# A change to a kernel

A Trainium2 kernel in Tile. Each change is traced through the code before it is run; then its result is given, and at the end why.

## The inputs

The reference program's inputs, by name, type and shape:

~~~text
L0_attn_a_x: float32 [4, 512, 128]
L0_attn_a_W: float32 [400, 128]
L0_attn_b_Wi: float32 [128, 128]
L0_attn_b_Wf: float32 [128, 128]
L0_attn_b_Wg: float32 [128, 128]
L0_attn_b_conv_i: float32 [128, 4]
L0_attn_b_conv_f: float32 [128, 4]
L0_attn_b_g_norm_weight: float32 [128]
L0_attn_b_Wo: float32 [128, 128]
L0_ffn_gate_w: float32 [8, 128]
L0_ffn_expert_bias: float32 [8]
L0_ffn_w1: float32 [8, 128, 352]
L0_ffn_w2: float32 [8, 352, 128]
L0_ffn_w3: float32 [8, 128, 352]
~~~

## The kernel

This version passes the check below.

~~~python
from contextlib import ExitStack
import concourse.bass as bass
import concourse.tile as tile
from concourse import mybir
from concourse.masks import make_identity
from concourse._compat import with_exitstack
FP = mybir.dt.float32
BF = mybir.dt.bfloat16
I32 = mybir.dt.int32
AF = mybir.ActivationFunctionType
ALU = mybir.AluOpType
AX = mybir.AxisListType
PSUM = bass.MemoryType.PSUM
P = 128
LN_EPS = 1e-5
ATT_EPS = 1e-7
RMS_EPS = 1e-5
NEG = -30000.0
LOW = -3.0e38
@with_exitstack
def kernel_body(
    ctx: ExitStack,
    tc: tile.TileContext,
    x: bass.AP,
    W: bass.AP,
    Wi: bass.AP,
    Wf: bass.AP,
    Wg: bass.AP,
    conv_i: bass.AP,
    conv_f: bass.AP,
    g_norm: bass.AP,
    Wo: bass.AP,
    gate_w: bass.AP,
    expert_bias: bass.AP,
    w1: bass.AP,
    w2: bass.AP,
    w3: bass.AP,
    out: bass.AP,
):
    nc = tc.nc
    B, T, C = x.shape
    NB = T // P
    NH = W.shape[0] - 3 * C
    HS = C // NH
    HV = HS + 1
    NG = NH // 4
    NE, _, HID = w1.shape
    CK = conv_i.shape[1]
    FCH = [(f, min(P, HID - f)) for f in range(0, HID, P)]
    assert T == 4 * P and C == P and HS == 8
    const = ctx.enter_context(tc.tile_pool(name="const", bufs=1))
    resid = ctx.enter_context(tc.tile_pool(name="resid", bufs=2 * B))
    lnp = ctx.enter_context(tc.tile_pool(name="ln", bufs=2))
    xs = []
    for b in range(B):
        xb = resid.tile([P, NB, C], FP, tag="x", name=f"x0_{b}")
        nc.sync.dma_start(out=xb, in_=x[b].rearrange("(n p) c -> p n c", p=P))
        xs.append(xb)
    wnat = const.tile([P, 2 * NG + 2, C], FP, tag="wnat", name="wnat")
    nc.vector.memset(wnat, 0.0)
    for qk in range(2):
        rows = W[qk * C : (qk + 1) * C, :].rearrange("(g j d) c -> j d g c", j=4, d=HS)
        for j in range(4):
            nc.scalar.dma_start(
                out=wnat[32 * j : 32 * j + HS, qk * NG : (qk + 1) * NG, :], in_=rows[j]
            )
    nc.scalar.dma_start(out=wnat[:, 2 * NG, :], in_=W[2 * C : 3 * C, :])
    nc.scalar.dma_start(out=wnat[:NH, 2 * NG + 1, :], in_=W[3 * C : 3 * C + NH, :])
    gnat = const.tile([NE, C], FP, tag="gnat", name="gnat")
    nc.scalar.dma_start(out=gnat, in_=gate_w)
    bias8 = const.tile([P, NE], FP, tag="bias8", name="bias8")
    nc.scalar.dma_start(out=bias8, in_=expert_bias.partition_broadcast(P))
    w1s = const.tile([P, NE, HID], FP, tag="w1s", name="w1s")
    w3s = const.tile([P, NE, HID], FP, tag="w3s", name="w3s")
    w2s = const.tile([P, NE, len(FCH), C], FP, tag="w2s", name="w2s")
    nc.sync.dma_start(out=w1s, in_=w1.rearrange("e c f -> c e f"))
    nc.sync.dma_start(out=w3s, in_=w3.rearrange("e c f -> c e f"))
    for k, (f0, fn) in enumerate(FCH):
        nc.sync.dma_start(
            out=w2s[:fn, :, k, :], in_=w2[:, f0 : f0 + fn, :].rearrange("e f c -> f e c")
        )
    hw = const.tile([P, 4, C], FP, tag="hw", name="hw")
    for k, w in enumerate((Wi, Wf, Wg, Wo)):
        nc.sync.dma_start(out=hw[:, k, :], in_=w)
    cw = const.tile([P, 2, CK], FP, tag="cw", name="cw")
    nc.sync.dma_start(out=cw[:, 0, :], in_=conv_i)
    nc.sync.dma_start(out=cw[:, 1, :], in_=conv_f)
    gn = const.tile([P, 1], FP, tag="gn", name="gn")
    nc.sync.dma_start(out=gn, in_=g_norm.unsqueeze(1))
    ident = const.tile([P, P], FP, tag="ident", name="ident")
    make_identity(nc, ident)
    ones = const.tile([P, P], FP, tag="ones", name="ones")
    nc.gpsimd.memset(ones, 1.0)
    upto = const.tile([P, P], FP, tag="upto", name="upto")
    nc.gpsimd.affine_select(
        out=upto, in_=ones, pattern=[[1, P]], compare_op=ALU.is_ge, fill=0.0,
        base=0, channel_multiplier=-1,
    )
    after = const.tile([P, P], FP, tag="after", name="after")
    nc.gpsimd.affine_select(
        out=after, in_=ones, pattern=[[-1, P]], compare_op=ALU.is_gt, fill=0.0,
        base=0, channel_multiplier=1,
    )
    negm = const.tile([P, P], FP, tag="negm", name="negm")
    nc.vector.tensor_scalar(negm, upto, -NEG, NEG, ALU.mult, ALU.add)
    negm4 = const.tile([P, 4, P], BF, tag="negm4", name="negm4")
    nc.vector.tensor_copy(negm4, negm.unsqueeze(1).to_broadcast([P, 4, P]))
    identb = const.tile([P, P], BF, tag="identb", name="identb")
    nc.vector.tensor_copy(identb, ident)
    eps = const.tile([P, 1], FP, tag="eps", name="eps")
    nc.vector.memset(eps, LN_EPS)
    reps = const.tile([P, 1], FP, tag="reps", name="reps")
    nc.vector.memset(reps, RMS_EPS)
    aeps = const.tile([P, 1], FP, tag="aeps", name="aeps")
    nc.vector.memset(aeps, ATT_EPS)
    eidx = const.tile([P, NE], FP, tag="eidx", name="eidx")
    for e in range(NE):
        nc.gpsimd.memset(eidx[:, e : e + 1], float(e - NE))
    def center(xb, ss, nm):
        sm = lnp.tile([P, NB], FP, tag="ln_sm", name=f"sm_{nm}")
        nc.vector.tensor_reduce(sm, xb, AX.X, ALU.add)
        nc.vector.tensor_scalar_mul(sm, sm, 1.0 / C)
        xc = lnp.tile([P, NB, C], FP, tag="ln_xc", name=f"xc_{nm}", bufs=B)
        nc.vector.tensor_tensor(
            xc, xb, sm.unsqueeze(2).to_broadcast([P, NB, C]), ALU.subtract
        )
        sq = lnp.tile([P, NB, C], FP, tag="ln_sq", name=f"sq_{nm}")
        nc.scalar.activation(sq, xc, AF.Square)
        nc.vector.tensor_reduce(ss, sq, AX.X, ALU.add)
        return xc
    def inv_std(ss, n, nm):
        nc.scalar.activation(ss, ss, AF.Sqrt, bias=eps, scale=1.0 / C)
        nc.vector.reciprocal(ss, ss)
    def scaled(xc, rs, nm):
        xn = lnp.tile([P, NB, C], FP, tag="ln_xn", name=f"xn_{nm}")
        nc.vector.tensor_tensor(
            xn, xc, rs.unsqueeze(2).to_broadcast([P, NB, C]), ALU.mult
        )
        return xn
    def transposed(pool, tag, dst, xn, nm):
        ps = pool.tile([P, NB, C], FP, tag=tag, name=f"ps_{nm}")
        for n in range(NB):
            nc.tensor.transpose(ps[:, n, :], xn[:, n, :], ident)
        nc.scalar.copy(dst, ps.rearrange("p n c -> p (n c)"))
    def attention():
        ctx_a = ExitStack()
        ap1 = ctx_a.enter_context(tc.tile_pool(name="a1", bufs=1))
        ap2 = ctx_a.enter_context(tc.tile_pool(name="a2", bufs=2))
        ap3 = ctx_a.enter_context(tc.tile_pool(name="a3", bufs=3))
        ps_m = ctx_a.enter_context(tc.tile_pool(name="pa_m", bufs=2, space=PSUM))
        ps_s = ctx_a.enter_context(tc.tile_pool(name="pa_s", bufs=2, space=PSUM))
        ps_o = ctx_a.enter_context(tc.tile_pool(name="pa_o", bufs=1, space=PSUM))
        wT = ap1.tile([P, 2 * NG + 2, P], FP, tag="wT", name="wT")
        for k0 in range(0, 2 * NG + 2, 4):
            kn = min(4, 2 * NG + 2 - k0)
            pw = ps_m.tile([P, 4, P], FP, tag="m", name=f"pw_{k0}")
            for k in range(kn):
                nc.tensor.transpose(pw[:, k, :], wnat[:, k0 + k, :], ident)
            nc.vector.tensor_copy(wT[:, k0 : k0 + kn, :], pw[:, :kn, :])
        od = ps_o.tile([P, T], FP, tag="od", name="od")
        oo = ps_o.tile([P, (NB - 1) * P], FP, tag="oo", name="oo")
        nc.vector.memset(od, 0.0)
        nc.vector.memset(oo, 0.0)
        ss = ap1.tile([P, B, NB], FP, tag="ss", name="ss_a")
        xcs = [center(xs[b], ss[:, b, :], f"a{b}") for b in range(B)]
        inv_std(ss, B * NB, "a")
        xnT = []
        pr = ps_m.tile([P, B * NB, NH], FP, tag="m", name="pr")
        for b in range(B):
            xn = scaled(xcs[b], ss[:, b, :], f"a{b}")
            t = ap1.tile([P, T], FP, tag=f"xnT{b}", name=f"xnT_{b}")
            transposed(ps_s, "s", t, xn, f"a{b}")
            xnT.append(t)
            for n in range(NB):
                nc.tensor.matmul(
                    pr[:, b * NB + n, :], t[:, n * P : (n + 1) * P],
                    wT[:, 2 * NG + 1, :NH], start=True, stop=True,
                )
        lg = ap1.tile([P, B * NB, NH], FP, tag="lg", name="lg")
        rneg = ap1.tile([P, B * NB, NH], FP, tag="rneg", name="rneg")
        nc.vector.tensor_scalar(lg, pr, 0.0, None, ALU.min)
        nc.vector.scalar_tensor_tensor(rneg, lg, 2.0, pr, ALU.mult, ALU.subtract)
        nc.scalar.activation(rneg, rneg, AF.Exp)
        nc.scalar.activation(rneg, rneg, AF.Ln, bias=ones[:, 0:1])
        nc.vector.tensor_tensor(lg, lg, rneg, ALU.subtract)
        pairs = [(i, j) for i in range(1, NB) for j in range(i)]
        def per_batch(b):
            v = ap2.tile([P, NB, NH, HV], FP, tag="v", name=f"v_{b}")
            o = ap2.tile([P, len(pairs), NH, HV], FP, tag="vo", name=f"vo_{b}")
            nc.gpsimd.memset(v[:, :, :, HS:HV], 1.0)
            pv = ps_m.tile([P, NB, C], FP, tag="m", name=f"pv_{b}")
            for n in range(NB):
                nc.tensor.matmul(
                    pv[:, n, :], xnT[b][:, n * P : (n + 1) * P], wT[:, 2 * NG, :],
                    start=True, stop=True,
                )
            nc.scalar.copy(
                v.rearrange("p n h w -> p (n h) w")[:, :, 0:HS],
                pv.rearrange("p n (h d) -> p (n h) d", d=HS),
            )
            pe = ps_m.tile([P, NB - 1 + len(pairs), NH], FP, tag="m", name=f"pe_{b}")
            for i in range(1, NB):
                nc.tensor.matmul(
                    pe[:, i - 1, :], upto, lg[:, b * NB + i, :], start=True, stop=True
                )
            for k, (i, j) in enumerate(pairs):
                for m in range(j, i):
                    nc.tensor.matmul(
                        pe[:, NB - 1 + k, :], after if m == j else ones,
                        lg[:, b * NB + m, :], start=(m == j), stop=(m == i - 1),
                    )
            ab = ap2.tile([P, NB - 1 + len(pairs), NH], FP, tag="ab", name=f"ab_{b}")
            nc.scalar.activation(ab, pe, AF.Exp)
            for k, (i, j) in enumerate(pairs):
                nc.gpsimd.tensor_tensor(
                    o[:, k, :, :], v[:, j, :, :],
                    ab[:, NB - 1 + k, :].unsqueeze(2).to_broadcast([P, NH, HV]), ALU.mult,
                )
            yb = ap2.tile([P, NB, NH, HV], FP, tag="yb", name=f"yb_{b}")
            return v, o, ab, yb
        def absolute(dst, src):
            nc.vector.tensor_scalar(
                dst.bitcast(I32), src.bitcast(I32), 0x7FFFFFFF, None, ALU.bitwise_and
            )
        SLOT = (0, 0, 2, 1)
        def front(b, g):
            qk = []
            for w in range(2):
                pq = ps_m.tile([P, T], FP, tag="m", name=f"pq_{b}_{g}_{w}")
                nc.tensor.matmul(pq, wT[:, w * NG + g, :], xnT[b], start=True, stop=True)
                t = ap3.tile([P, T], FP, tag=f"qk{w}", name=f"qk_{b}_{g}_{w}")
                if w == 0:
                    nc.scalar.copy(t, pq)
                else:
                    nc.vector.tensor_copy(t, pq)
                qk.append(t)
            qT, kT = qk
            ea = ap2.tile([P, 4, P], FP, tag="ea", name=f"ea_{b}_{g}")
            eb = ap2.tile([P, 4, NB - 1, P], FP, tag="eb", name=f"eb_{b}_{g}")
            for i in range(NB):
                lm = ap3.tile([P, 4, P], FP, tag="lm", name=f"lm_{b}_{g}_{i}")
                nc.gpsimd.tensor_tensor(
                    lm, upto.unsqueeze(1).to_broadcast([P, 4, P]),
                    lg[:, b * NB + i, 4 * g : 4 * g + 4].unsqueeze(2).to_broadcast([P, 4, P]),
                    ALU.mult,
                )
                pd = ps_m.tile([P, 4, P], FP, tag="m", name=f"pd_{b}_{g}_{i}")
                nc.tensor.matmul(pd, after, lm, start=True, stop=False)
                nc.tensor.matmul(pd, identb, negm4, start=False, stop=True)
                nc.scalar.activation(ea if i == 0 else eb[:, :, SLOT[i], :], pd, AF.Exp)
            pas, pbs = [], []
            for pp in range(2):
                sa = ps_s.tile([P, 2, T], FP, tag="s", name=f"sa_{b}_{g}_{pp}")
                for u in range(2):
                    r = slice(32 * (2 * pp + u), 32 * (2 * pp + u) + HS)
                    nc.tensor.matmul(sa[:, u, :], kT[r, 0:P], qT[r, :], start=True, stop=True)
                pa = ap2.tile([P, 2, T], FP, tag=f"pa{pp}", name=f"pa_{b}_{g}_{pp}")
                absolute(pa, sa)
                nc.scalar.activation(pa, pa, AF.Square, bias=aeps)
                nc.gpsimd.tensor_tensor(
                    pa[:, :, 0:P], pa[:, :, 0:P], ea[:, 2 * pp : 2 * pp + 2, :], ALU.mult
                )
                pas.append(pa)
                for u in range(2):
                    hh = 2 * pp + u
                    r = slice(32 * hh, 32 * hh + HS)
                    sb = ps_s.tile([P, 2, T], FP, tag="s", name=f"sb_{b}_{g}_{hh}")
                    for bank, c0, s, t0, t1 in (
                        (0, 0, 1, 2, 4), (0, 256, 1, 1, 2), (1, 0, 3, 3, 4), (1, 128, 2, 2, 4),
                    ):
                        nc.tensor.matmul(
                            sb[:, bank, c0 : c0 + (t1 - t0) * P], kT[r, s * P : (s + 1) * P],
                            qT[r, t0 * P : t1 * P], start=True, stop=True,
                        )
                    pb = ap2.tile([P, 2, 384], FP, tag=f"pb{hh}", name=f"pb_{b}_{g}_{hh}")
                    absolute(pb, sb[:, :, 0:384])
                    nc.scalar.activation(pb, pb, AF.Square, bias=aeps)
                    diag = pb.rearrange("p a c -> p (a c)")[:, 256:640]
                    nc.gpsimd.tensor_tensor(
                        diag, diag, eb[:, hh, :, :].rearrange("p i t -> p (i t)"), ALU.mult
                    )
                    pbs.append(pb.rearrange("p a c -> p (a c)"))
            return pas, pbs
        PCOL = {(1, 1): 256, (2, 1): 0, (3, 1): 128, (2, 2): 512, (3, 2): 640, (3, 3): 384}
        def back(b, g, v, o, ab, yb, pas, pbs):
            for hh in range(4):
                h = 4 * g + hh
                rows = slice(32 * hh, 32 * hh + HV)
                def p_of(i, j):
                    if j == 0:
                        return pas[hh // 2][:, hh % 2, i * P : (i + 1) * P]
                    return pbs[hh][:, PCOL[i, j] : PCOL[i, j] + P]
                for i in range(NB):
                    cols = slice(i * P, (i + 1) * P)
                    nc.tensor.matmul(
                        od[rows, cols], v[:, i, h, :], p_of(i, i), start=True, stop=True
                    )
                for i in range(1, NB):
                    cols = slice((i - 1) * P, i * P)
                    for j in range(i):
                        nc.tensor.matmul(
                            oo[rows, cols], o[:, pairs.index((i, j)), h, :], p_of(i, j),
                            start=(j == 0), stop=(j == i - 1),
                        )
            ods = ap2.tile([P, T], FP, tag="ods", name=f"ods_{b}_{g}")
            nc.scalar.copy(ods, od)
            oos = ap2.tile([P, (NB - 1) * P], FP, tag="oos", name=f"oos_{b}_{g}")
            nc.vector.tensor_copy(oos, oo)
            to = ps_m.tile([P, NB - 1, 4, 32], FP, tag="m", name=f"to_{b}_{g}")
            for i in range(NB - 1):
                nc.tensor.transpose(
                    to[:, i, :, :].rearrange("p h w -> p (h w)"),
                    oos[:, i * P : (i + 1) * P], ident,
                )
            yo = ap2.tile([P, NB - 1, 4, HV], FP, tag="yo", name=f"yo_{b}_{g}")
            nc.vector.tensor_tensor(
                yo, to[:, :, :, 0:HV],
                ab[:, 0 : NB - 1, 4 * g : 4 * g + 4].unsqueeze(3).to_broadcast(
                    [P, NB - 1, 4, HV]
                ),
                ALU.mult,
            )
            td = ps_m.tile([P, NB, 4, 32], FP, tag="m", name=f"td_{b}_{g}")
            for i in range(NB):
                nc.tensor.transpose(
                    td[:, i, :, :].rearrange("p h w -> p (h w)"),
                    ods[:, i * P : (i + 1) * P], ident,
                )
            hs = slice(4 * g, 4 * g + 4)
            nc.vector.tensor_copy(yb[:, 0, hs, :], td[:, 0, :, 0:HV])
            nc.vector.tensor_tensor(yb[:, 1:, hs, :], td[:, 1:, :, 0:HV], yo, ALU.add)
        def finish(b, yb):
            rc = ap2.tile([P, NB * NH], FP, tag="rc", name=f"rc_{b}")
            y = yb.rearrange("p n h w -> p (n h) w")
            nc.vector.reciprocal(rc, y[:, :, HS])
            ym = ap2.tile([P, NB * NH, HS], FP, tag="ym", name=f"ym_{b}")
            nc.vector.tensor_tensor(
                ym, y[:, :, 0:HS], rc.unsqueeze(2).to_broadcast([P, NB * NH, HS]), ALU.mult
            )
            xb = resid.tile([P, NB, C], FP, tag="x", name=f"x1_{b}")
            nc.vector.tensor_tensor(
                xb.rearrange("p n (h d) -> p (n h) d", d=HS),
                xs[b].rearrange("p n (h d) -> p (n h) d", d=HS), ym, ALU.add,
            )
            xs[b] = xb
        pending = None
        def flush():
            b, g, made, pa, pb = pending
            back(b, g, *made, pa, pb)
            if g == NG - 1:
                finish(b, made[-1])
        for b in range(B):
            made = per_batch(b)
            for g in range(NG):
                pa, pb = front(b, g)
                if pending is not None:
                    flush()
                pending = (b, g, made, pa, pb)
        flush()
        ctx_a.close()
    def ffn(gen, store):
        ctx_f = ExitStack()
        fp1 = ctx_f.enter_context(tc.tile_pool(name=f"f1_{gen}", bufs=1))
        fp2 = ctx_f.enter_context(tc.tile_pool(name=f"f2_{gen}", bufs=2))
        fp3 = ctx_f.enter_context(tc.tile_pool(name=f"f3_{gen}", bufs=3))
        ps_m = ctx_f.enter_context(tc.tile_pool(name=f"pf_m{gen}", bufs=2, space=PSUM))
        ps_a = ctx_f.enter_context(tc.tile_pool(name=f"pf_a{gen}", bufs=2, space=PSUM))
        ps_o = ctx_f.enter_context(tc.tile_pool(name=f"pf_o{gen}", bufs=2, space=PSUM))
        gT = fp1.tile([P, NE], FP, tag="gT", name=f"gT_{gen}")
        pg = ps_m.tile([P, NE], FP, tag="m", name=f"pg_{gen}")
        nc.tensor.transpose(pg, gnat, ident[:NE, :NE])
        nc.vector.tensor_copy(gT, pg)
        def prep(b):
            nm = f"{gen}_{b}"
            ss = fp2.tile([P, NB], FP, tag="ss", name=f"ss_{nm}")
            xc = center(xs[b], ss, nm)
            inv_std(ss, NB, nm)
            xn = scaled(xc, ss, nm)
            xnT = fp2.tile([P, T], FP, tag="xnT", name=f"xnT_{nm}")
            transposed(ps_m, "m", xnT, xn, nm)
            pl = ps_m.tile([P, NB, NE], FP, tag="m", name=f"pl_{nm}")
            for n in range(NB):
                nc.tensor.matmul(
                    pl[:, n, :], xnT[:, n * P : (n + 1) * P], gT, start=True, stop=True
                )
            def small(tag):
                return fp2.tile([P, NB, NE], FP, tag=tag, name=f"{tag}_{nm}")
            def col(tag):
                return fp2.tile([P, NB], FP, tag=tag, name=f"{tag}_{nm}")
            def wide(c):
                return c.unsqueeze(2).to_broadcast([P, NB, NE])
            sc, key, hot1, hot2, tmp = (small(t) for t in ("sc", "key", "hot1", "hot2", "tmp"))
            mx = col("mx")
            nc.vector.tensor_reduce(mx, pl, AX.X, ALU.max)
            nc.vector.tensor_tensor(sc, pl, wide(mx), ALU.subtract)
            nc.scalar.activation(sc, sc, AF.Exp)
            nc.vector.tensor_reduce(mx, sc, AX.X, ALU.add)
            nc.vector.reciprocal(mx, mx)
            nc.vector.tensor_tensor(sc, sc, wide(mx), ALU.mult)
            nc.vector.tensor_tensor(
                key, sc, bias8.unsqueeze(1).to_broadcast([P, NB, NE]), ALU.add
            )
            ids = eidx.unsqueeze(1).to_broadcast([P, NB, NE])
            best = col("best")
            for k, hot in enumerate((hot1, hot2)):
                if k:
                    nc.vector.scalar_tensor_tensor(key, hot1, LOW, key, ALU.mult, ALU.add)
                nc.vector.tensor_reduce(best, key, AX.X, ALU.max)
                nc.vector.tensor_tensor(tmp, key, wide(best), ALU.is_equal)
                nc.vector.tensor_tensor(tmp, tmp, ids, ALU.mult)
                nc.vector.tensor_reduce(best, tmp, AX.X, ALU.min)
                nc.vector.tensor_tensor(hot, wide(best), ids, ALU.is_equal)
            nc.vector.tensor_tensor(hot1, hot1, hot2, ALU.add)
            nc.vector.tensor_tensor(sc, sc, hot1, ALU.mult)
            xsT = fp2.tile([P, NE, T], FP, tag="xsT", name=f"xsT_{nm}")
            for n in range(NB):
                dg = fp2.tile([P, NE, P], FP, tag="dg", name=f"dg_{nm}_{n}")
                nc.gpsimd.tensor_tensor(
                    dg, ident.unsqueeze(1).to_broadcast([P, NE, P]),
                    sc[:, n, :].unsqueeze(2).to_broadcast([P, NE, P]), ALU.mult,
                )
                for q in range(0, NE, 4):
                    px = ps_m.tile([P, 4, P], FP, tag="m", name=f"px_{nm}_{n}_{q}")
                    nc.tensor.matmul(px, xn[:, n, :], dg[:, q : q + 4, :], start=True, stop=True)
                    nc.vector.tensor_copy(xsT[:, q : q + 4, n * P : (n + 1) * P], px)
            return xsT
        def experts(b, xsT):
            nm = f"{gen}_{b}"
            po = ps_o.tile([P, T], FP, tag="o", name=f"po_{nm}")
            last = NE * len(FCH) - 1
            waiting = []
            def second():
                u, e, k, fn, h = waiting.pop(0)
                nc.tensor.matmul(
                    po, w2s[:fn, e, k, :], h[:fn, :], start=(u == 0), stop=(u == last)
                )
            for e in range(NE):
                for k, (f0, fn) in enumerate(FCH):
                    u = e * len(FCH) + k
                    a1 = ps_a.tile([P, T], FP, tag="a1", name=f"a1_{nm}_{u}")
                    nc.tensor.matmul(
                        a1[:fn, :], w1s[:, e, f0 : f0 + fn], xsT[:, e, :], start=True, stop=True
                    )
                    a3 = ps_a.tile([P, T], FP, tag="a3", name=f"a3_{nm}_{u}")
                    nc.tensor.matmul(
                        a3[:fn, :], w3s[:, e, f0 : f0 + fn], xsT[:, e, :], start=True, stop=True
                    )
                    sl = fp3.tile([P, T], FP, tag="sl", name=f"sl_{nm}_{u}")
                    nc.scalar.activation(sl[:fn, :], a1[:fn, :], AF.Silu)
                    h = fp3.tile([P, T], FP, tag="h", name=f"h_{nm}_{u}")
                    nc.vector.tensor_tensor(h[:fn, :], sl[:fn, :], a3[:fn, :], ALU.mult)
                    waiting.append((u, e, k, fn, h))
                    if len(waiting) > 1:
                        second()
            second()
            ot = fp2.tile([P, T], FP, tag="ot", name=f"ot_{nm}")
            nc.scalar.copy(ot, po)
            pt = ps_m.tile([P, NB, C], FP, tag="m", name=f"pt_{nm}")
            for n in range(NB):
                nc.tensor.transpose(pt[:, n, :], ot[:, n * P : (n + 1) * P], ident)
            xb = resid.tile([P, NB, C], FP, tag="x", name=f"xf_{nm}")
            nc.vector.tensor_tensor(xb, xs[b], pt, ALU.add)
            xs[b] = xb
            if store:
                nc.sync.dma_start(out=out[b].rearrange("(n p) c -> p n c", p=P), in_=xb)
        ready = [prep(0)]
        for b in range(B):
            if b + 1 < B:
                ready.append(prep(b + 1))
            experts(b, ready[b])
        ctx_f.close()
    def hgrn():
        ctx_h = ExitStack()
        hp1 = ctx_h.enter_context(tc.tile_pool(name="h1", bufs=1))
        hp2 = ctx_h.enter_context(tc.tile_pool(name="h2", bufs=2))
        hpB = ctx_h.enter_context(tc.tile_pool(name="hB", bufs=B))
        ps_t = ctx_h.enter_context(tc.tile_pool(name="ph_t", bufs=2, space=PSUM))
        ps_p = ctx_h.enter_context(tc.tile_pool(name="ph_p", bufs=3, space=PSUM))
        ps_y = ctx_h.enter_context(tc.tile_pool(name="ph_y", bufs=1, space=PSUM))
        ss = hp1.tile([P, B, NB], FP, tag="ss", name="ss_h")
        xcs = [center(xs[b], ss[:, b, :], f"h{b}") for b in range(B)]
        inv_std(ss, B * NB, "h")
        pss = ps_y.tile([P, B, NB], FP, tag="pss", name="pss")
        gated = []
        for b in range(B):
            xn = scaled(xcs[b], ss[:, b, :], f"h{b}")
            xnT = hp2.tile([P, T], FP, tag="xnT", name=f"xnT_h{b}")
            transposed(ps_t, "t", xnT, xn, f"h{b}")
            acc = []
            for w in range(2):
                pp = ps_p.tile([P, T], FP, tag="p", name=f"pp_{b}_{w}")
                nc.tensor.matmul(pp, hw[:, w, :], xnT, start=True, stop=True)
                raw = hp2.tile([P, CK - 1 + T], FP, tag=f"raw{w}", name=f"raw_{b}_{w}")
                nc.gpsimd.memset(raw[:, 0 : CK - 1], 0.0)
                nc.scalar.copy(raw[:, CK - 1 :], pp)
                a = hp2.tile([P, T], FP, tag=f"acc{w}", name=f"acc_{b}_{w}")
                nc.vector.tensor_scalar(a, raw[:, 0:T], cw[:, w, 0:1], None, ALU.mult)
                for k in range(1, CK):
                    nc.vector.scalar_tensor_tensor(
                        a, raw[:, k : k + T], cw[:, w, k : k + 1], a, ALU.mult, ALU.add
                    )
                acc.append(a)
            pg = ps_p.tile([P, T], FP, tag="p", name=f"pg_{b}")
            nc.tensor.matmul(pg, hw[:, 2, :], xnT, start=True, stop=True)
            def full(tag):
                return hp2.tile([P, T], FP, tag=tag, name=f"{tag}_{b}")
            fg, si, sg, om, o, o2 = (full(t) for t in ("fg", "si", "sg", "om", "o", "o2"))
            nc.scalar.activation(fg, acc[1], AF.Sigmoid)
            nc.scalar.activation(si, acc[0], AF.Sigmoid)
            nc.scalar.activation(sg, pg, AF.Sigmoid)
            nc.gpsimd.tensor_scalar(om, fg, -1.0, 1.0, ALU.mult, ALU.add)
            nc.gpsimd.tensor_tensor(si, si, acc[0], ALU.mult)
            nc.gpsimd.tensor_tensor(si, si, om, ALU.mult)
            nc.vector.tensor_tensor_scan(o, fg, si, 0.0, ALU.mult, ALU.add)
            nc.scalar.activation(o2, o, AF.Square)
            for n in range(NB):
                nc.tensor.matmul(
                    pss[:, b, n : n + 1], o2[:, n * P : (n + 1) * P], ones[:, 0:1],
                    start=True, stop=True,
                )
            nc.vector.tensor_tensor(sg, sg, pg, ALU.mult)
            og = hpB.tile([P, T], FP, tag="og", name=f"og_{b}")
            nc.vector.scalar_tensor_tensor(og, o, gn, sg, ALU.mult, ALU.mult)
            gated.append(og)
        rr = hp1.tile([P, B, NB], FP, tag="rr", name="rr")
        nc.scalar.activation(rr, pss, AF.Sqrt, bias=reps, scale=1.0 / C)
        nc.vector.reciprocal(rr, rr)
        for b in range(B):
            py = ps_t.tile([P, NB, C], FP, tag="t", name=f"py_{b}")
            for n in range(NB):
                nc.tensor.matmul(
                    py[:, n, :], gated[b][:, n * P : (n + 1) * P], hw[:, 3, :],
                    start=True, stop=True,
                )
            ym = hp2.tile([P, NB, C], FP, tag="ym", name=f"ymh_{b}")
            nc.vector.tensor_tensor(
                ym, py, rr[:, b, :].unsqueeze(2).to_broadcast([P, NB, C]), ALU.mult
            )
            xb = resid.tile([P, NB, C], FP, tag="x", name=f"xh_{b}")
            nc.vector.tensor_tensor(xb, xs[b], ym, ALU.add)
            xs[b] = xb
        ctx_h.close()
    attention()
    ffn(1, False)
    hgrn()
    ffn(2, True)
_INS = [
    "L0_attn_a_x", "L0_attn_a_W", "L0_attn_b_Wi", "L0_attn_b_Wf", "L0_attn_b_Wg",
    "L0_attn_b_conv_i", "L0_attn_b_conv_f", "L0_attn_b_g_norm_weight", "L0_attn_b_Wo",
    "L0_ffn_gate_w", "L0_ffn_expert_bias", "L0_ffn_w1", "L0_ffn_w2", "L0_ffn_w3",
]
_OUTS = [((4, 512, 128), "float32")]
def kernel(**inputs):
    import numpy as _np
    import concourse.bacc as _bacc
    import concourse.tile as _tile
    from concourse import mybir as _mybir
    from concourse.bass_utils import run_bass_kernel_spmd as _run
    nc = _bacc.Bacc("TRN2", target_bir_lowering=False, num_devices=1)
    arrays, args = {}, []
    for name in _INS:
        a = _np.ascontiguousarray(inputs[name])
        arrays[f"in_{name}_dram"] = a
        args.append(nc.dram_tensor(f"in_{name}_dram", a.shape, _mybir.dt.from_np(a.dtype), kind="ExternalInput").ap())
    for i, (shape, dtype) in enumerate(_OUTS):
        dt = _mybir.dt.from_np(_np.dtype(dtype))
        args.append(nc.dram_tensor(f"out_{i}_dram", shape, dt, kind="ExternalOutput").ap())
    with _tile.TileContext(nc) as tc:
        kernel_body(tc, *args)
    r = _run(nc, [arrays], core_ids=[0])
    got = tuple(r.results[0][f"out_{i}_dram"] for i in range(len(_OUTS)))
    return got[0]
~~~

## The check

Each version is built for the chip and then run in the instruction-level simulator with its race detector on. The run must end, and the outputs must be finite and agree with the reference within bounds. A version can fail by a data race, a semaphore race, a deadlock, NaN or inf, wrong values, a read of memory that it has not written, or a refusal by the build. The simulator fills memory that was never written with NaN and refuses most reads of bytes that still belong to an earlier tile. Tile gives a tile its slot at its first write; tiles of one tag take their slots in the order in which the code first writes them, while other ready work may be reordered; a deadlock over slots is found when the kernel is built. The race detector takes semaphore waits and drains, with what follows from them, as order. Queue order serves between TensorE's matmuls and transposes, except in the row-tile case below; on another engine it does not order a compute instruction's write after an earlier compute instruction's read, whatever the distance. It also counts as data races, when nothing orders them, two engines on one PSUM bank and 32-partition quadrant, reads included; two matmuls from different row tiles of one tiling mode into one bank and quadrant; and two Pool instructions in which different Q7 cores both read or both write the same 16 partitions, the cores being counted from each operand's start partition. A wait on an engine's compute instruction covers its earlier compute instructions. Most reads of SBUF or PSUM bytes last written under another tensor's name are refused, padding included.

## Change 1, to the kernel above

~~~diff
--- before.py
+++ after.py
@@ -56,16 +56,11 @@
         xb = resid.tile([P, NB, C], FP, tag="x", name=f"x0_{b}")
         nc.sync.dma_start(out=xb, in_=x[b].rearrange("(n p) c -> p n c", p=P))
         xs.append(xb)
-    wnat = const.tile([P, 2 * NG + 2, C], FP, tag="wnat", name="wnat")
-    nc.vector.memset(wnat, 0.0)
-    for qk in range(2):
-        rows = W[qk * C : (qk + 1) * C, :].rearrange("(g j d) c -> j d g c", j=4, d=HS)
-        for j in range(4):
-            nc.scalar.dma_start(
-                out=wnat[32 * j : 32 * j + HS, qk * NG : (qk + 1) * NG, :], in_=rows[j]
-            )
-    nc.scalar.dma_start(out=wnat[:, 2 * NG, :], in_=W[2 * C : 3 * C, :])
-    nc.scalar.dma_start(out=wnat[:NH, 2 * NG + 1, :], in_=W[3 * C : 3 * C + NH, :])
+    wnat = const.tile([P, 4, C], FP, tag="wnat", name="wnat")
+    nc.scalar.dma_start(
+        out=wnat[:, 0:3, :], in_=W[0 : 3 * C, :].rearrange("(k p) c -> p k c", p=P)
+    )
+    nc.scalar.dma_start(out=wnat[:NH, 3, :], in_=W[3 * C : 3 * C + NH, :])
     gnat = const.tile([NE, C], FP, tag="gnat", name="gnat")
     nc.scalar.dma_start(out=gnat, in_=gate_w)
     bias8 = const.tile([P, NE], FP, tag="bias8", name="bias8")
@@ -150,13 +145,17 @@
         ps_m = ctx_a.enter_context(tc.tile_pool(name="pa_m", bufs=2, space=PSUM))
         ps_s = ctx_a.enter_context(tc.tile_pool(name="pa_s", bufs=2, space=PSUM))
         ps_o = ctx_a.enter_context(tc.tile_pool(name="pa_o", bufs=1, space=PSUM))
-        wT = ap1.tile([P, 2 * NG + 2, P], FP, tag="wT", name="wT")
-        for k0 in range(0, 2 * NG + 2, 4):
-            kn = min(4, 2 * NG + 2 - k0)
-            pw = ps_m.tile([P, 4, P], FP, tag="m", name=f"pw_{k0}")
-            for k in range(kn):
-                nc.tensor.transpose(pw[:, k, :], wnat[:, k0 + k, :], ident)
-            nc.vector.tensor_copy(wT[:, k0 : k0 + kn, :], pw[:, :kn, :])
+        wT = ap1.tile([P, 4, P], FP, tag="wT", name="wT")
+        pw = ps_m.tile([P, 4, P], FP, tag="m", name="pw")
+        for k in range(3):
+            nc.tensor.transpose(pw[:, k, :], wnat[:, k, :], ident)
+        nc.tensor.transpose(pw[:, 3, :NH], wnat[:NH, 3, :], ident[:NH, :NH])
+        nc.vector.tensor_copy(wT[:, 0:3, :], pw[:, 0:3, :])
+        nc.vector.tensor_copy(wT[:, 3, :NH], pw[:, 3, :NH])
+        hsel = ap1.tile([P, NG], FP, tag="hsel", name="hsel")
+        nc.vector.tensor_reduce(
+            hsel, ident.rearrange("p (j g d) -> p g j d", g=NG, d=HS), AX.XY, ALU.add
+        )
         od = ps_o.tile([P, T], FP, tag="od", name="od")
         oo = ps_o.tile([P, (NB - 1) * P], FP, tag="oo", name="oo")
         nc.vector.memset(od, 0.0)
@@ -174,7 +173,7 @@
             for n in range(NB):
                 nc.tensor.matmul(
                     pr[:, b * NB + n, :], t[:, n * P : (n + 1) * P],
-                    wT[:, 2 * NG + 1, :NH], start=True, stop=True,
+                    wT[:, 3, :NH], start=True, stop=True,
                 )
         lg = ap1.tile([P, B * NB, NH], FP, tag="lg", name="lg")
         rneg = ap1.tile([P, B * NB, NH], FP, tag="rneg", name="rneg")
@@ -185,13 +184,22 @@
         nc.vector.tensor_tensor(lg, lg, rneg, ALU.subtract)
         pairs = [(i, j) for i in range(1, NB) for j in range(i)]
         def per_batch(b):
+            pq = ps_m.tile([P, T], FP, tag="m", name=f"pq_{b}")
+            nc.tensor.matmul(pq, wT[:, 0, :], xnT[b], start=True, stop=True)
+            qT = ap2.tile([P, T], FP, tag="qT", name=f"qT_{b}")
+            nc.scalar.copy(qT, pq)
+            pk = ps_m.tile([P, T], FP, tag="m", name=f"pk_{b}")
+            nc.tensor.matmul(pk, wT[:, 1, :], xnT[b], start=True, stop=True)
+            kT = ap2.tile([P, NG, T], FP, tag="kT", name=f"kT_{b}")
+            for g in range(NG):
+                nc.vector.tensor_scalar(kT[:, g, :], pk, hsel[:, g : g + 1], None, ALU.mult)
             v = ap2.tile([P, NB, NH, HV], FP, tag="v", name=f"v_{b}")
             o = ap2.tile([P, len(pairs), NH, HV], FP, tag="vo", name=f"vo_{b}")
             nc.gpsimd.memset(v[:, :, :, HS:HV], 1.0)
             pv = ps_m.tile([P, NB, C], FP, tag="m", name=f"pv_{b}")
             for n in range(NB):
                 nc.tensor.matmul(
-                    pv[:, n, :], xnT[b][:, n * P : (n + 1) * P], wT[:, 2 * NG, :],
+                    pv[:, n, :], xnT[b][:, n * P : (n + 1) * P], wT[:, 2, :],
                     start=True, stop=True,
                 )
             nc.scalar.copy(
@@ -217,118 +225,93 @@
                     ab[:, NB - 1 + k, :].unsqueeze(2).to_broadcast([P, NH, HV]), ALU.mult,
                 )
             yb = ap2.tile([P, NB, NH, HV], FP, tag="yb", name=f"yb_{b}")
-            return v, o, ab, yb
+            return qT, kT, v, o, ab, yb
         def absolute(dst, src):
             nc.vector.tensor_scalar(
                 dst.bitcast(I32), src.bitcast(I32), 0x7FFFFFFF, None, ALU.bitwise_and
             )
-        SLOT = (0, 0, 2, 1)
-        def front(b, g):
-            qk = []
-            for w in range(2):
-                pq = ps_m.tile([P, T], FP, tag="m", name=f"pq_{b}_{g}_{w}")
-                nc.tensor.matmul(pq, wT[:, w * NG + g, :], xnT[b], start=True, stop=True)
-                t = ap3.tile([P, T], FP, tag=f"qk{w}", name=f"qk_{b}_{g}_{w}")
-                if w == 0:
-                    nc.scalar.copy(t, pq)
-                else:
-                    nc.vector.tensor_copy(t, pq)
-                qk.append(t)
-            qT, kT = qk
-            ea = ap2.tile([P, 4, P], FP, tag="ea", name=f"ea_{b}_{g}")
-            eb = ap2.tile([P, 4, NB - 1, P], FP, tag="eb", name=f"eb_{b}_{g}")
+        ROUND = (
+            ((0, 0, 4),),
+            ((1, 1, 3), (3, 3, 1)),
+            ((2, 2, 2),),
+        )
+        AT = {(t, 0): (0, t * P) for t in range(NB)}
+        AT.update({(1, 1): (1, 0), (2, 1): (1, P), (3, 1): (1, 2 * P), (3, 3): (1, 3 * P)})
+        AT.update({(2, 2): (2, 0), (3, 2): (2, P)})
+        def decay(b, g, i, dec):
+            lm = ap3.tile([P, 4, P], FP, tag="lm", name=f"lm_{b}_{g}_{i}")
+            nc.gpsimd.tensor_tensor(
+                lm, upto.unsqueeze(1).to_broadcast([P, 4, P]),
+                lg[:, b * NB + i, g::NG].unsqueeze(2).to_broadcast([P, 4, P]), ALU.mult,
+            )
+            pd = ps_m.tile([P, 4, P], FP, tag="m", name=f"pd_{b}_{g}_{i}")
+            nc.tensor.matmul(pd, after, lm, start=True, stop=False)
+            nc.tensor.matmul(pd, identb, negm4, start=False, stop=True)
+            nc.scalar.activation(dec[:, i, :, :], pd, AF.Exp)
+        def scores(b, g, qT, kT, rnd, pair, dec):
+            sp = ps_s.tile([P, 2, T], FP, tag="s", name=f"s_{b}_{g}_{rnd}_{pair}")
+            n = 0
+            for s, t0, tn in ROUND[rnd]:
+                for u in range(2):
+                    r = slice(32 * (2 * pair + u), 32 * (2 * pair + u) + 32)
+                    nc.tensor.matmul(
+                        sp[:, u, n : n + tn * P], kT[r, g, s * P : (s + 1) * P],
+                        qT[r, t0 * P : (t0 + tn) * P], start=True, stop=True,
+                    )
+                n += tn * P
+            pa = ap2.tile([P, 2, n], FP, tag=f"p{rnd}{pair}", name=f"p_{b}_{g}_{rnd}_{pair}")
+            absolute(pa, sp[:, :, 0:n])
+            nc.scalar.activation(pa, pa, AF.Square, bias=aeps)
             for i in range(NB):
-                lm = ap3.tile([P, 4, P], FP, tag="lm", name=f"lm_{b}_{g}_{i}")
-                nc.gpsimd.tensor_tensor(
-                    lm, upto.unsqueeze(1).to_broadcast([P, 4, P]),
-                    lg[:, b * NB + i, 4 * g : 4 * g + 4].unsqueeze(2).to_broadcast([P, 4, P]),
-                    ALU.mult,
-                )
-                pd = ps_m.tile([P, 4, P], FP, tag="m", name=f"pd_{b}_{g}_{i}")
-                nc.tensor.matmul(pd, after, lm, start=True, stop=False)
-                nc.tensor.matmul(pd, identb, negm4, start=False, stop=True)
-                nc.scalar.activation(ea if i == 0 else eb[:, :, SLOT[i], :], pd, AF.Exp)
-            pas, pbs = [], []
-            for pp in range(2):
-                sa = ps_s.tile([P, 2, T], FP, tag="s", name=f"sa_{b}_{g}_{pp}")
-                for u in range(2):
-                    r = slice(32 * (2 * pp + u), 32 * (2 * pp + u) + HS)
-                    nc.tensor.matmul(sa[:, u, :], kT[r, 0:P], qT[r, :], start=True, stop=True)
-                pa = ap2.tile([P, 2, T], FP, tag=f"pa{pp}", name=f"pa_{b}_{g}_{pp}")
-                absolute(pa, sa)
-                nc.scalar.activation(pa, pa, AF.Square, bias=aeps)
-                nc.gpsimd.tensor_tensor(
-                    pa[:, :, 0:P], pa[:, :, 0:P], ea[:, 2 * pp : 2 * pp + 2, :], ALU.mult
-                )
-                pas.append(pa)
-                for u in range(2):
-                    hh = 2 * pp + u
-                    r = slice(32 * hh, 32 * hh + HS)
-                    sb = ps_s.tile([P, 2, T], FP, tag="s", name=f"sb_{b}_{g}_{hh}")
-                    for bank, c0, s, t0, t1 in (
-                        (0, 0, 1, 2, 4), (0, 256, 1, 1, 2), (1, 0, 3, 3, 4), (1, 128, 2, 2, 4),
-                    ):
+                at, c = AT[i, i]
+                if at == rnd:
+                    d = pa[:, :, c : c + P]
+                    nc.gpsimd.tensor_tensor(
+                        d, d, dec[:, i, 2 * pair : 2 * pair + 2, :], ALU.mult
+                    )
+            return pa
+        def values(g, v, o, tiles, jobs):
+            for i, j in jobs:
+                rnd, c = AT[i, j]
+                for hh in range(4):
+                    h = NG * hh + g
+                    rows = slice(32 * hh, 32 * hh + HV)
+                    p = tiles[rnd, hh // 2][:, hh % 2, c : c + P]
+                    if i == j:
                         nc.tensor.matmul(
-                            sb[:, bank, c0 : c0 + (t1 - t0) * P], kT[r, s * P : (s + 1) * P],
-                            qT[r, t0 * P : t1 * P], start=True, stop=True,
+                            od[rows, i * P : (i + 1) * P], v[:, i, h, :], p,
+                            start=True, stop=True,
                         )
-                    pb = ap2.tile([P, 2, 384], FP, tag=f"pb{hh}", name=f"pb_{b}_{g}_{hh}")
-                    absolute(pb, sb[:, :, 0:384])
-                    nc.scalar.activation(pb, pb, AF.Square, bias=aeps)
-                    diag = pb.rearrange("p a c -> p (a c)")[:, 256:640]
-                    nc.gpsimd.tensor_tensor(
-                        diag, diag, eb[:, hh, :, :].rearrange("p i t -> p (i t)"), ALU.mult
-                    )
-                    pbs.append(pb.rearrange("p a c -> p (a c)"))
-            return pas, pbs
-        PCOL = {(1, 1): 256, (2, 1): 0, (3, 1): 128, (2, 2): 512, (3, 2): 640, (3, 3): 384}
-        def back(b, g, v, o, ab, yb, pas, pbs):
-            for hh in range(4):
-                h = 4 * g + hh
-                rows = slice(32 * hh, 32 * hh + HV)
-                def p_of(i, j):
-                    if j == 0:
-                        return pas[hh // 2][:, hh % 2, i * P : (i + 1) * P]
-                    return pbs[hh][:, PCOL[i, j] : PCOL[i, j] + P]
-                for i in range(NB):
-                    cols = slice(i * P, (i + 1) * P)
-                    nc.tensor.matmul(
-                        od[rows, cols], v[:, i, h, :], p_of(i, i), start=True, stop=True
-                    )
-                for i in range(1, NB):
-                    cols = slice((i - 1) * P, i * P)
-                    for j in range(i):
+                    else:
                         nc.tensor.matmul(
-                            oo[rows, cols], o[:, pairs.index((i, j)), h, :], p_of(i, j),
+                            oo[rows, (i - 1) * P : i * P], o[:, pairs.index((i, j)), h, :], p,
                             start=(j == 0), stop=(j == i - 1),
                         )
+        def outputs(b, g, ab, yb):
+            oos = ap2.tile([P, (NB - 1) * P], FP, tag="oos", name=f"oos_{b}_{g}")
+            nc.vector.tensor_copy(oos, oo)
             ods = ap2.tile([P, T], FP, tag="ods", name=f"ods_{b}_{g}")
             nc.scalar.copy(ods, od)
-            oos = ap2.tile([P, (NB - 1) * P], FP, tag="oos", name=f"oos_{b}_{g}")
-            nc.vector.tensor_copy(oos, oo)
             to = ps_m.tile([P, NB - 1, 4, 32], FP, tag="m", name=f"to_{b}_{g}")
             for i in range(NB - 1):
                 nc.tensor.transpose(
                     to[:, i, :, :].rearrange("p h w -> p (h w)"),
                     oos[:, i * P : (i + 1) * P], ident,
                 )
-            yo = ap2.tile([P, NB - 1, 4, HV], FP, tag="yo", name=f"yo_{b}_{g}")
-            nc.vector.tensor_tensor(
-                yo, to[:, :, :, 0:HV],
-                ab[:, 0 : NB - 1, 4 * g : 4 * g + 4].unsqueeze(3).to_broadcast(
-                    [P, NB - 1, 4, HV]
-                ),
-                ALU.mult,
-            )
             td = ps_m.tile([P, NB, 4, 32], FP, tag="m", name=f"td_{b}_{g}")
             for i in range(NB):
                 nc.tensor.transpose(
                     td[:, i, :, :].rearrange("p h w -> p (h w)"),
                     ods[:, i * P : (i + 1) * P], ident,
                 )
-            hs = slice(4 * g, 4 * g + 4)
-            nc.vector.tensor_copy(yb[:, 0, hs, :], td[:, 0, :, 0:HV])
-            nc.vector.tensor_tensor(yb[:, 1:, hs, :], td[:, 1:, :, 0:HV], yo, ALU.add)
+            yo = ap2.tile([P, NB - 1, 4, HV], FP, tag="yo", name=f"yo_{b}_{g}")
+            nc.vector.tensor_tensor(
+                yo, to[:, :, :, 0:HV],
+                ab[:, 0 : NB - 1, g::NG].unsqueeze(3).to_broadcast([P, NB - 1, 4, HV]),
+                ALU.mult,
+            )
+            nc.vector.tensor_copy(yb[:, 0, g::NG, :], td[:, 0, :, 0:HV])
+            nc.vector.tensor_tensor(yb[:, 1:, g::NG, :], td[:, 1:, :, 0:HV], yo, ALU.add)
         def finish(b, yb):
             rc = ap2.tile([P, NB * NH], FP, tag="rc", name=f"rc_{b}")
             y = yb.rearrange("p n h w -> p (n h) w")
@@ -343,20 +326,48 @@
                 xs[b].rearrange("p n (h d) -> p (n h) d", d=HS), ym, ALU.add,
             )
             xs[b] = xb
-        pending = None
-        def flush():
-            b, g, made, pa, pb = pending
-            back(b, g, *made, pa, pb)
-            if g == NG - 1:
-                finish(b, made[-1])
-        for b in range(B):
-            made = per_batch(b)
-            for g in range(NG):
-                pa, pb = front(b, g)
-                if pending is not None:
-                    flush()
-                pending = (b, g, made, pa, pb)
-        flush()
+        steps = [(b, g) for b in range(B) for g in range(NG)]
+        made = per_batch(0)
+        prev = None
+        with tc.manual_schedule():
+            for n in range(len(steps) + 1):
+                cur = None
+                if n < len(steps):
+                    b, g = steps[n]
+                    if g == 0 and b:
+                        made = nxt
+                    cur = (b, g, made, {}, ap2.tile([P, NB, 4, P], FP, tag="dec", name=f"dec_{b}_{g}"))
+                def score(rnd, pair):
+                    if cur is not None:
+                        b, g, m, tiles, dec = cur
+                        tiles[rnd, pair] = scores(b, g, m[0], m[1], rnd, pair, dec)
+                def dcy(i):
+                    if cur is not None:
+                        decay(cur[0], cur[1], i, cur[4])
+                def vals(*jobs):
+                    if prev is not None:
+                        values(prev[1], prev[2][2], prev[2][3], prev[3], jobs)
+                dcy(0)
+                score(0, 0)
+                score(0, 1)
+                dcy(1)
+                vals((0, 0), (1, 0))
+                dcy(3)
+                score(1, 0)
+                vals((2, 0), (2, 1), (1, 1))
+                score(1, 1)
+                vals((3, 0), (3, 1), (3, 2))
+                dcy(2)
+                score(2, 0)
+                vals((3, 3), (2, 2))
+                score(2, 1)
+                if cur is not None and cur[1] == NG - 1 and cur[0] + 1 < B:
+                    nxt = per_batch(cur[0] + 1)
+                if prev is not None:
+                    outputs(prev[0], prev[1], prev[2][4], prev[2][5])
+                    if prev[1] == NG - 1:
+                        finish(prev[0], prev[2][5])
+                prev = cur
         ctx_a.close()
     def ffn(gen, store):
         ctx_f = ExitStack()
~~~

### Trace

1. Hunks in order.
- `wnat` becomes [P,4,C], with no memset and two DMAs; slot 3 is written on `:NH` partitions only.
- `wT` becomes [P,4,P]; there is one `pw` (tag m) and a new `hsel` [P,NG].
- `pr` reads `wT[:, 3, :NH]`.
- `per_batch` gains `pq`, `pk` (tag m), `qT`, and `kT` [P,NG,T]; `pv` reads `wT[:, 2, :]`.
- `front` and `back` become `decay`, `scores`, `values`, `outputs`. Heads of group g are now `g::NG`. New tags are `dec` and `p{rnd}{pair}`. `sp` uses tag s.
- The driver is a 17-trip loop under `tc.manual_schedule()`.

2. Constants. C=128 and HS=8 give NH=16, NG=4, HV=9, NB=4, T=512, B=4. PSUM: m is 2×1 bank, s is 2×2 banks, and `od` and `oo` take 1 each, 8 banks in all. The largest `sp` is [P,2,512] fp32, 2 banks. The new m tiles `pq`, `pk` and `pw` are 2 KiB each, so the count stays at 8.

3. Is unwritten `wnat` read now that the memset is gone? The transposes read `wnat[:, 0..2, :]`, fully loaded, and `wnat[:NH, 3, :]`, the loaded part. The copies read `pw[:, 0:3, :]` and `pw[:, 3, :NH]`, both written. The only reader of `wT` slot 3 is `wT[:, 3, :NH]`. The memset's only dependents were the old DMAs and transposes. No unwritten byte is read.

4. Head mapping. Partition p of `qT` and `kT` is channel p = 32j + 8g + d, which is head 4j+g. `hsel[p,g]` sums `ident` over j and d, so it is 1 where (p//8)%4 = g. Contracting over partitions 32hh..32hh+31 with `kT[r, g]` masked leaves head 4hh+g. `lg[..., g::NG]`, `ab[..., g::NG]`, `yb[..., g::NG, :]` and `h = NG * hh + g` all name that head at position hh. `kT` is written by VectorE with one PSUM tensor input and an SBUF pointer scalar, which is legal. `pq` is read only by ScalarE and `pk` only by VectorE.

5. Score layout.
- Round 0: key block 0, queries 0..3, columns 0..511, matching `AT[t,0] = (0, t*P)`.
- Round 1: s=1 with queries 1..3 at columns 0..383, then s=3 with query 3 at 384..511, matching (1,1)→0, (2,1)→128, (3,1)→256, (3,3)→384.
- Round 2: s=2 with queries 2 and 3 at columns 0..255, matching (2,2)→0 and (3,2)→128.

Do two row tiles share a bank? u selects both the row tile and the bank: `sp[:, u, …]` has stride 2 KiB. Each bank therefore gets one row tile within a tile's life, and slot reuse waits on `absolute`. Every such matmul has `start=True, stop=True`, so cleared bits do no harm.

6. `dec` order. The code runs `dcy(0)` before round 0 (needs i=0), `dcy(1)` and `dcy(3)` before round 1, and `dcy(2)` before round 2. Each slice is written before its Pool read. The `pd` group is two adjacent matmuls in its own bank.

7. `od` in `values`. All its matmuls are single groups. Head hh writes partitions 32hh..32hh+8, its own quadrant. Rows 9..31 of each quadrant hold the initial memset, and the tile is never reallocated. The full reads by `nc.scalar.copy(ods, od)` and `tensor_copy(oos, oo)` are of written bytes.

8. `oo` accumulation. `oo` is one bank with three column groups per quadrant. The Trainium skill page PSUM — Partial Sum Buffer states that a first-matmul flag clears the written bits of the whole bank over the quadrants written, and warns that two open groups in one bank and quadrant corrupt each other. Is any group interrupted? Program order per quadrant:
- (1,0): start and stop, columns 0..127.
- (2,0): start, columns 128..255; then (2,1): accumulate, stop.
- (3,0): start, columns 256..383; (3,1): accumulate; (3,2): accumulate, stop.

Within `vals((2,0),(2,1),(1,1))` the four hh starts of (2,0) hit four different quadrants. No `oo` start falls between a group's first and last matmul, and (1,1) goes to `od`, another bank. The old `back` had one uninterrupted sequence per head. Here correctness rests on TensorE receiving these matmuls in the written order. The same page says matmuls start and complete in program order. The scheduler cannot hoist (3,0) ahead of (2,1) of one head: both write one bank of the tile `oo`, and Tile gives two such TensorE instructions queue order. Both read tiles from the previous trip, (3,0) the round-0 tile and (2,1) the round-1 tile. By then the `od`/`oo` writes also wait on the previous trip's `ods`/`oos` copies. As written, the groups close cleanly.

9. Slots for `p{rnd}{pair}` (bufs 2). Trip n writes one tile per tag and reads trip n−1's. The slot taken at trip n belonged to trip n−2, whose last readers are in trip n−1. `dec` is read only in its own trip, so two slots are ample. Tag s: each `sp` is released by its `absolute` right after the matmuls.

10. Slots for per-batch tags (bufs 2). `per_batch(1)` runs at trip 3 while batch 0 is live, which fills two slots. `per_batch(2)` runs at trip 7 and needs batch 0's slots. Batch 0's `qT`/`kT` end at trip 3, `v` and `o` at trip 4's `vals`, and `ab` and `yb` at trip 4's `outputs` and `finish`. All come before trip 7. `per_batch(3)` at trip 11 follows batch 1's end at trip 8. At trip 16 `cur` is None, so only `vals`, `outputs` and `finish(3)` run. `nxt` is set at trip 3 before its use at trip 4.

11. Tag m (2 slots). Can a third tile wait on a reader placed later? In `per_batch`, `pq` is released by the next line's copy, `pk` by its four scalings, `pv` by its copy and `pe` by its Exp, each before the next-but-one tile. In `outputs` the order is now `to`, `td`, then their readers: two live tiles. `to` needs the slot of the tile two back, a `pd` or `pv`, whose reader precedes it. The next trip's first `pd` takes `to`'s slot after the `yo` multiply, which is earlier in program order. `pr` follows `pw` and is released by the `rneg` line. No cycle arises.

12. Engine pairs on PSUM. `od` has TensorE writes and a ScalarE read; `oo` has TensorE writes and a VectorE read. Both are tracked tiles and no explicit semaphores are added. The Pool operands `lm`, `d` and `dec` all start at partition 0 with 128 partitions.

13. SBUF. Tags removed per partition: `ea` 4K, `eb` 12K, `pa` 16K, `pb` 24K, `qk` 12K, plus 6K from `wnat` and `wT`, 74 KiB in all. Tags added: `qT` 4K, `kT` 16K, `dec` 16K, p0x 16K, p1x 16K, p2x 8K, 76 KiB in all. Growth is about 2 KiB.

14. Weighing. No certain fault appears in the printed lines. The open points are the unseen `tc.manual_schedule()` and the four-dimensional `AX.XY` reduce for `hsel`, either of which could draw a build refusal. The riskiest new access is the interleaved accumulation into `oo`, closed by `vals((2, 0), (2, 1), (1, 1))` and `vals((3, 0), (3, 1), (3, 2))` keeping each group contiguous. The version is expected to pass.

Verdict before the run: it passes the check (chance of passing: 70 in 100).

### Result

The version passed the check.

## Why change 1 passed

A near version failed with a data race:

~~~text
PsumBankConflict: PSUM bank conflict (core 0): PE WRITE(s_0_0_2_0_360) and the earlier PE WRITE(s_0_0_2_0_360) both use PSUM bank 2, partitions 0-31, and nothing orders them: the earlier instruction is PE instruction #80 and engine PE is only synchronized with PE instructions through #76. PSUM collision: two Tensor Engine matmuls from different row tiles (stationary operands at SBUF partitions 0 and 64, tiling mode 32x128) write the same PSUM bank quadrant (partitions 0-127 and 0-127) without ordering. The PE array runs different row tiles of one tiling mode concurrently; on trn2 this is NRT error 1004 (PSUM_COLLISION) at 4 or more fp32 columns per matmul and silently wrong sums at 1-2 colum [cut]
~~~

From that version to this one:

~~~diff
--- before.py
+++ after.py
@@ -250,29 +250,20 @@
             nc.scalar.activation(dec[:, i, :, :], pd, AF.Exp)
         def scores(b, g, qT, kT, rnd, pair, dec):
-            heads = range(4) if rnd == 2 else range(2 * pair, 2 * pair + 2)
-            n = 2 if rnd == 2 else 4
             sp = ps_s.tile([P, 2, T], FP, tag="s", name=f"s_{b}_{g}_{rnd}_{pair}")
+            n = 0
             for s, t0, tn in ROUND[rnd]:
-                c0 = AT[t0, s][1]
-                for hh in heads:
-                    r = slice(32 * hh, 32 * hh + 32)
-                    c = c0 + (hh // 2) * 2 * P if rnd == 2 else c0
+                for u in range(2):
+                    r = slice(32 * (2 * pair + u), 32 * (2 * pair + u) + 32)
                     nc.tensor.matmul(
-                        sp[:, hh % 2, c : c + tn * P], kT[r, g, s * P : (s + 1) * P],
+                        sp[:, u, n : n + tn * P], kT[r, g, s * P : (s + 1) * P],
                         qT[r, t0 * P : (t0 + tn) * P], start=True, stop=True,
                     )
-            pa = ap2.tile([P, 2, T], FP, tag=f"p{rnd}{pair}", name=f"p_{b}_{g}_{rnd}_{pair}")
-            absolute(pa, sp)
+                n += tn * P
+            pa = ap2.tile([P, 2, n], FP, tag=f"p{rnd}{pair}", name=f"p_{b}_{g}_{rnd}_{pair}")
+            absolute(pa, sp[:, :, 0:n])
             nc.scalar.activation(pa, pa, AF.Square, bias=aeps)
-            for i, j in ((0, 0), (1, 1), (3, 3), (2, 2)):
-                at, c = AT[i, j]
-                if at != rnd:
-                    continue
-                if rnd == 2:
-                    d = pa.rearrange("p u (w n c) -> p w u n c", w=2, c=P)[:, :, :, 0, :]
-                    e = dec[:, i, :, :].rearrange("p (w u) c -> p w u c", w=2)
-                    for w in range(2):
-                        nc.gpsimd.tensor_tensor(d[:, w], d[:, w], e[:, w], ALU.mult)
-                else:
+            for i in range(NB):
+                at, c = AT[i, i]
+                if at == rnd:
                     d = pa[:, :, c : c + P]
                     nc.gpsimd.tensor_tensor(
@@ -286,8 +277,5 @@
                     h = NG * hh + g
                     rows = slice(32 * hh, 32 * hh + HV)
-                    if rnd == 2:
-                        p = tiles[2, 0][:, hh % 2, c + (hh // 2) * 2 * P :][:, :P]
-                    else:
-                        p = tiles[rnd, hh // 2][:, hh % 2, c : c + P]
+                    p = tiles[rnd, hh // 2][:, hh % 2, c : c + P]
                     if i == j:
                         nc.tensor.matmul(
@@ -373,4 +361,5 @@
                 score(2, 0)
                 vals((3, 3), (2, 2))
+                score(2, 1)
                 if cur is not None and cur[1] == NG - 1 and cur[0] + 1 < B:
                     nxt = per_batch(cur[0] + 1)
~~~

The easiest place to break was the score matmuls in `scores`. Their stationary operand `kT[r, g, ...]` now spans 32 partitions starting at 0, 32, 64 or 96, so the four heads are four row tiles of one tiling mode. The deciding rule is in the check and in the Trainium skill page PSUM — Partial Sum Buffer, which agrees with the message: matmuls from different row tiles of one tiling mode must not write one bank and quadrant without order, and queue order does not give that order.

The line that keeps it right is `sp[:, u, n : n + tn * P]` with `r` built from `2 * pair + u`. Each `sp[:, u, :]` is 512 fp32, one bank, and receives one head only.

The near version packed all four heads of round 2 into one tile, with `heads = range(4) if rnd == 2` and `sp[:, hh % 2, c : c + tn * P]`. Head positions 0 and 2 then shared a bank at columns 0..255 and 256..511. The message names `s_0_0_2_0_360`, the round 2 tile of the first trip, and stationary partitions 0 and 64, which are those two heads. Disjoint columns did not help. The added `score(2, 1)` gives positions 2 and 3 their own tile. The starting kernel was protected by one `sb` tile per head and by one bank per head in `sa`. No chip run was made.

The trace in hindsight. Step 5 decided it: "u selects both the row tile and the bank", which is the rule the near version broke. No step's conclusion is found false. Step 11 is wrong in one detail: in trip 16 no `pd` or `pv` is made, so `to` takes the slot of trip 15's `to`, whose reader, the `yo` multiply, also comes earlier.

Step 14 left the left-out `tc.manual_schedule()` and the `AX.XY` reduce for `hsel` open. The pass settles that the build accepts both, and that in the simulated schedule no start on `oo` spoiled an open group. It settles nothing about the chip. Step 14 ranked `oo` as the riskiest access; the only failure shown by a run lay in `sp`.

To carry over. When a change packs matmuls whose stationary operands start at different 32-partition offsets into one PSUM tile, list the row tiles that write each 2 KiB bank and quadrant; two unordered row tiles of one tiling mode there collide even on disjoint columns.
